# A change to a kernel

A Trainium2 kernel in raw Bass. Each change is traced through the code before it is run; then its result is given, and at the end why.

## The inputs

The reference program's inputs, by name, type and shape:

~~~text
L0_attn_x: float32 [8, 1024, 256]
L0_attn_w_qkv: float32 [768, 256]
L0_attn_w_proj: float32 [256, 256]
L0_attn_b_proj: float32 [256]
L0_ffn_gate_w: float32 [16, 256]
L0_ffn_gate_b: float32 [16]
L0_ffn_We1: float32 [16, 256, 128]
L0_ffn_be1: float32 [16, 128]
L0_ffn_We2: float32 [16, 128, 256]
L0_ffn_be2: float32 [16, 256]
L0_ffn_We3: float32 [16, 256, 128]
L0_ffn_be3: float32 [16, 128]
L0_ffn_ws1: float32 [256, 256]
L0_ffn_bs1: float32 [256]
L0_ffn_ws2: float32 [256, 256]
L0_ffn_bs2: float32 [256]
L0_ffn_ws3: float32 [256, 256]
L0_ffn_bs3: float32 [256]
~~~

## The kernel

This version passes the check below. Parts that the changes do not touch are left out, as marked.

~~~python
from contextlib import ExitStack
import numpy as np
import concourse.bass as bass
from concourse import mybir
FP32, BF16 = mybir.dt.float32, mybir.dt.bfloat16
I32, U32 = mybir.dt.int32, mybir.dt.uint32
ALU, ACT, AX = mybir.AluOpType, mybir.ActivationFunctionType, mybir.AxisListType
P = 128
BATCHES, SEQ, C = 8, 1024, 256
TOKENS = BATCHES * SEQ
NT = SEQ // P
KC = C // P
# ... lines 13 to 39 left out
PAIRS = NT // 2
# ... lines 41 to 58 left out
def allocate(nc, ctx):
# ... lines 60 to 82 left out
    m.before = sb("before", [P, P], BF16)
# ... lines 84 to 151 left out
    m.qT_sb = m.att[:, 0:4 * C].rearrange("p (k n) -> p k n", k=2)
    m.prod_q = m.att[:, 4 * C:6 * C]
    m.g_sb = m.att[:, 6 * C:8 * C].rearrange("p (c n) -> p c n", c=KC)
    m.ctx_sb = m.att[:, 8 * C:9 * C].rearrange("p (c n) -> p c n", c=KC)
    m.ksum = m.att[:, 9 * C:10 * C]
    m.ones_f = sb("ones_f", [P, P])
    m.den = sb("den", [P, 2 * HEADS])
    m.z = sb("z", [P, 2 * HEADS])
    m.bank = [ctx.enter_context(nc.psum_tensor(f"bank{i}", [P, 512], FP32)) for i in range(8)]
    m.xs = [part.rearrange("p (i r) -> p i r", i=NT)
            for part in (m.rows[:, 0:NT * ROW], m.rows[:, NT * ROW:2 * NT * ROW], m.att[:, 0:NT * ROW],
                         m.w13[:, 0:NT * ROW], m.w13[:, NT * ROW:2 * NT * ROW])]
    spare = 2 * NT * ROW + KC * SEQ
    small = m.w13[:, spare:spare + 11 * NT]
    m.own = Names()
    m.own.stat, m.own.mv, m.own.ve, m.own.rstd, m.own.nmr = m.stat, m.mv, m.ve, m.rstd, m.nmr
    m.early = Names()
    m.early.stat = small[:, 0:6 * NT].rearrange("p (i k) -> p i k", i=NT)
    m.early.mv = small[:, 6 * NT:8 * NT].rearrange("p (i k) -> p i k", i=NT)
    m.early.ve, m.early.rstd, m.early.nmr = (small[:, k * NT:(k + 1) * NT] for k in (8, 9, 10))
    m.xnTs = [part.rearrange("p (c n) -> p c n", c=KC)
              for part in (m.xn[:, :, :].rearrange("p i c -> p (i c)"), m.xnT[:, :, :].rearrange("p c n -> p (c n)"),
                           m.w_att[:, :], m.w2[:, 0:KC * SEQ], m.w2[:, KC * SEQ:2 * KC * SEQ],
                           m.w13[:, 2 * NT * ROW:2 * NT * ROW + KC * SEQ], m.w13[:, NT * ROW:NT * ROW + KC * SEQ],
                           m.w13[:, 0:KC * SEQ])]
    m.yf = [buf[:, n * 2 * PIECE:(n + 1) * 2 * PIECE].rearrange("p (k n) -> p k n", k=2)
            for buf, count in ((m.rows, 2), (m.w13, 4)) for n in range(count)]
    def part(at, n, width):
        return m.rows[:, at:at + n * width].rearrange("p (n w) -> p n w", n=n)
    m.rin = part(0, SLOTS, ROW)
    m.rT = part(SLOTS * ROW, RB, C)
    m.rgT = part(SLOTS * ROW + RB * C, RB, P)
    m.rw13 = m.att[:, 0:RB * KC * C].rearrange("p (n w) -> p n w", n=RB)
    m.rsilu = m.att[:, RB * KC * C:RB * (KC * C + P)].rearrange("p (n w) -> p n w", n=RB)
    m.ry = m.xn
    m.table = m.att[0:1, NT * ROW:NT * ROW + 2 * TQ].bitcast(I32)
    m.gT = m.work.rearrange("p (g m n) -> p g m n", g=2, m=2)
    m.silu = sb("silu", [P, 2, HALF])
    m.kq = m.work.rearrange("p (i n) -> p i n", i=NT)
    m.ylq = m.rows[:, 0:YSLOTS * 4 * C].rearrange("p (s k n) -> p s k n", s=YSLOTS, k=2)
    m.m_sb = m.rows[:, YSLOTS * 4 * C:YSLOTS * 4 * C + KC * C].rearrange("p (c n) -> p c n", c=KC)
    m.ksum_part = m.rows[:, YSLOTS * 4 * C + KC * C:YSLOTS * 4 * C + 2 * KC * C].rearrange("p (h n) -> p h n", h=2)
# ... lines 194 to 204 stand in the diff
    if L and b < EARLY:
        return XS + b % 2
    return (b - LEAD[L]) % XS
def rows_sent(r):
    return 16 * 2 * NT * sum(buffer_of(q) == buffer_of(r) for q in range(r + 1))
def user_of(r, place):
    return max([q for q in range(r) if place(q) == place(r)], default=None)
def slots_of(r):
    return r % BATCHES % XS
def xnT_of(r):
    L, b = divmod(r, BATCHES)
    return (3, 4, 5, 6, 7, 0, 1, 2)[b] if L else b % XS
def early(r):
    return BATCHES <= r < BATCHES + EARLY
def early_in(b, step):
    e, late = divmod(b - 1 - step, 2)
    return BATCHES + e if not late and 0 <= e < EARLY else None
def part_of(n):
    if n == 0:
        return 0, "up", 0
    b, k = divmod(n - 1, 6)
    return ((b, "up", 1), (b, "up", 2), (b, "down", 0), (b, "up", 3), (b + 1, "up", 0), (b, "down", 1))[k]
def slot_uses(L, n):
    return len(range(n, TILES * (L + 1), SLOTS))
def program(nc, m, d, sem):
    s = Names()
    s.passed = sem("waits_passed")
    s.pool_steps, s.dve_steps = sem("pool_steps"), sem("dve_steps")
    s.bias_loaded, s.bias_split, s.bias_bounced = sem("bias_loaded"), sem("bias_split"), sem("bias_bounced")
    s.rows_zeroed, s.bias_placed = sem("rows_zeroed"), sem("bias_placed")
    s.x_in = [sem(f"x_in{b}") for b in range(BATCHES)]
    s.weights_in, s.experts_in, s.att_weights_in = sem("ffn_weights_in"), sem("experts_in"), sem("att_weights_in")
    s.spare_out, s.setup_done = sem("spare_out"), sem("setup_done")
    s.stats_ready, s.rstd_ready, s.nmr_ready = sem("stats_ready"), sem("rstd_ready"), sem("nmr_ready")
    s.xn_half, s.xT_ready, s.xT_copied = sem("xn_half"), sem("xT_ready"), sem("xT_copied")
    s.logits_ready, s.shift_ready, s.exp_ready = sem("logits_ready"), sem("shift_ready"), sem("exp_ready")
    s.sel_ready, s.rank_ready, s.rank_read = sem("sel_ready"), sem("rank_ready"), sem("rank_read")
    s.h1_ready, s.h3_ready, s.silu_ready = sem("h1_ready"), sem("h3_ready"), sem("silu_ready")
    s.gated_ready, s.y_ready, s.y_added = sem("gated_ready"), sem("y_ready"), sem("y_added")
    s.weights_ready, s.slots_ready, s.meta_written = sem("weights_ready"), sem("slots_ready"), sem("meta_written")
    s.pads_ready, s.padded, s.table_ready = sem("pads_ready"), sem("padded"), sem("table_ready")
    s.bs2_in, s.be2_in, s.bias_added = sem("bs2_in"), sem("be2_in"), sem("bias_added")
# ... lines 247 to 295 left out
    with nc.Block() as block:
        @block.sync
        def _(sp):
# ... lines 299 to 308 left out
            def load_rows(L):
# ... lines 310 to 313 left out
                for i in range(TILES):
                    t = L * TILES + i
                    if i == SLOTS:
                        sp.wait_ge(s.y_ready, DOWNS[L])
# ... lines 318 to 380 left out
        def _(pe):
            def transpose(r, n):
                g, c = divmod(n, KC)
                pe.wait_ge(s.xn_half, 2 * r + g + 1)
                wait(pe, s.xT_copied, 4 * r + n)
                if n == 0:
                    wait(pe, s.rank_read, r - 1)
                    if early(r):
                        pe.wait_ge(s.a_xT_copied, 4 * (2 * (r - BATCHES) + 2))
                    if r == BATCHES + EARLY:
                        pe.wait_ge(s.a_xT_copied, 4 * BATCHES)
                for j in range(4):
                    last = nc.tensor.transpose(xT_ps[:, j * P:(j + 1) * P],
                                               m.xs[buffer_of(r)][:, 4 * g + j, c * P:(c + 1) * P], m.ident[:])
                last.then_inc(s.xT_ready, 1)
# ... lines 396 to 410 left out
            def up(r, u, between):
# ... lines 412 to 418 left out
                if (r, u) in HELD_UP:
# ... lines 420 to 429 left out
            def down(r, g, between):
# ... lines 431 to 433 left out
                if (r, g) in HELD_DOWN:
# ... lines 435 to 445 left out
            def shared(L, n, between=lambda j: None):
                b, kind, k = part_of(n)
                if b == BATCHES:
                    return
                if kind == "up":
                    up(L * BATCHES + b, k, between)
                else:
                    down(L * BATCHES + b, k, between)
            def rank(r):
                ranks = ranks_of(r)
                pe.wait_ge(s.sel_ready, r + 1)
                if not early(r):
                    pe.wait_ge(s.xT_copied, 4 * (r + 1 if r % BATCHES == BATCHES - 1 else r + 2))
                nc.tensor.matmul(ranks, m.before[:], m.sel[:].rearrange("p i e -> p (i e)"), start=True, stop=False)
                for i in range(NT):
                    last = nc.tensor.matmul(ranks.rearrange("p (i e) -> p i e", e=E)[:, i + 1:, :], m.ones_b[:],
                                            m.sel[:, i:i + 1, :].to_broadcast([P, NT - i, E]),
                                            start=False, stop=i == NT - 1)
                last.then_inc(s.rank_ready, 1)
            def tables(L):
                pe.wait_ge(s.table_ready, L + 1)
                pe.wait_ge(s.rank_read, BATCHES * (L + 1))
                for n in range(4):
                    last = nc.tensor.matmul(xT_ps[:, n * P:(n + 1) * P], m.tabf[:, n:n + 1].to_broadcast([P, P]),
                                            m.ident[:], start=True, stop=True)
                last.then_inc(s.rows_ready, 1)
            def tile_biases(L):
                if L == 0:
                    pe.wait_ge(s.experts_in, 16 * len(expert_loads))
                pe.wait_ge(s.is_expert_ready, L + 1)
                for n in range(2):
                    last = nc.tensor.matmul(logits_ps[:, n * TILES:(n + 1) * TILES],
                                            m.b13[0:E, n * INTER:(n + 1) * INTER], m.is_expert[0:E, :],
                                            start=True, stop=True)
                last.then_inc(s.tile_b13_ready, 1)
            def route(L):
                for b in range(LEAD[L], BATCHES):
                    r = L * BATCHES + b
                    more = b + 1 < BATCHES
                    def gate_pair(j):
                        gate(r, 2 * j)
                        gate(r, 2 * j + 1)
                    def first_half(j):
                        if more and j % 2 == 0:
                            transpose(r + 1, j // 2)
                    def second_half(j):
                        if more and j % 2 == 0:
                            transpose(r + 1, 2 + j // 2)
                    n, end = FIRST[L][b - LEAD[L]:b - LEAD[L] + 2]
# ... lines 495 to 508 stand in the diff
                        continue
                    shared(L, n, gate_pair)
                    shared(L, n + 1)
                    shared(L, n + 2, first_half)
                    shared(L, n + 3, second_half)
                    if n + 4 < end:
                        shared(L, n + 4)
                    rank(r)
                for n in TAIL[L]:
                    shared(L, n)
                    if n == TAIL[L][2]:
                        tables(L)
                    if n == TAIL[L][4]:
                        tile_biases(L)
            def expert_at(i):
                _, (loaded,) = nc.values_load_multi_w_load_instructions(
                    m.table[0:1, i:i + 1], engines=(pe.engine,), min_val=0, max_val=(E - 1) * C,
                    skip_runtime_bounds_check_because="the table's making bounds them")
                return loaded
            def experts(L):
                pe.wait_ge(s.tile_b13_copied, L + 1)
                if L:
                    pe.wait_ge(s.experts_in, 16 * (len(expert_loads) + 2))
                pe.wait_ge(s.gated_ready, UPS[L])
                pe.wait_ge(s.y_added, DOWNS[L])
                for i in range(-2, TILES + 2):
                    t = L * TILES + i
                    if routed(i + 2):
                        a = t + 2
                        pe.wait_ge(s.rows_in[a % SLOTS], 16 * (a // SLOTS) + 16)
                        wait(pe, s.rT_copied, a - 1)
                        for c in range(KC):
                            last = nc.tensor.transpose(rT_ps[a % 2][:, c * P:(c + 1) * P],
                                                       m.rin[:, a % SLOTS, c * P:(c + 1) * P], m.ident[:])
                        last.then_inc(s.rT_ready, 1)
                    if routed(i):
                        pe.wait_ge(s.rw13_copied, t + 1)
                        pe.wait_ge(s.rT_copied, t + 1)
                        wait(pe, s.rgated_ready, t + 1 - RB)
                        for n in range(2):
                            for c in range(KC):
                                last = nc.tensor.matmul(rh_ps[t % RB][:, n * P:(n + 1) * P],
# ... lines 551 to 656 left out
            for n in HELD[0]:
                shared(0, n)
# ... lines 659 to 707 left out
            for n in HELD[1]:
                shared(1, n)
        @block.scalar
        def _(act):
# ... lines 712 to 720 left out
                for i in tiles:
                    last = nc.scalar.activation(m.xs[buffer_of(r)][:, i, 0:C], m.xres[:, b, i, :], ACT.Identity,
                                                bias=own.nmr[:, i:i + 1], scale=own.rstd[:, i:i + 1])
                    if i % PAIRS == PAIRS - 1:
                        last.then_inc(s.xn_half, 1)
            def copy_xT(r, n):
                g, c = divmod(n, KC)
                act.wait_ge(s.xT_ready, 4 * r + n + 1)
                if XS <= r < BATCHES:
                    act.wait_ge(s.h3_ready, 4 * (r - XS) + 4)
                elif r == 0:
                    act.wait_ge(s.bias_bounced, 16)
                elif r == BATCHES + EARLY:
                    act.wait_ge(s.scattered[XS + 1], rows_sent(BATCHES + 1))
                elif r == BATCHES + EARLY + 1:
                    act.wait_ge(s.scattered[XS], rows_sent(BATCHES + 2))
                if r > BATCHES + EARLY:
                    act.wait_ge(s.ay_ready, BATCHES * PAIRS)
                nc.scalar.copy(m.xnTs[xnT_of(r)][:, c, g * HALF:(g + 1) * HALF], xT_ps[:]).then_inc(s.xT_copied, 1)
            def shared(L, n):
                b, kind, u = part_of(n)
                if b == BATCHES or kind == "down":
                    return
                mi = u % 2
                act.wait_ge(s.h1_ready, 4 * (L * BATCHES + b) + u + 1)
                nc.scalar.activation(m.silu[:, mi, :], h1_ps[mi][:], ACT.Silu,
                                     bias=m.bs1[:, mi:mi + 1]).then_inc(s.silu_ready, 1)
            def exponentials(r):
                act.wait_ge(s.shift_ready, r + 1)
                nc.scalar.activation(m.ex[:], m.sh[:], ACT.Exp).then_inc(s.exp_ready, 1)
            def meta(r):
                b = r % BATCHES
                xs = m.xs[buffer_of(r)]
                act.wait_ge(s.sel_ready, r + 1)
                nc.scalar.copy(xs[:, :, C:C + 1], m.tok[:, b, :].rearrange("p (i o) -> p i o", o=1))
                nc.scalar.copy(xs[:, :, C + 1:C + 3], m.rr[:].rearrange("p k i -> p i k")).then_inc(s.meta_written, 1)
            def route(L):
                for b in range(LEAD[L], BATCHES):
                    r = L * BATCHES + b
                    more = b + 1 < BATCHES
                    n, end = FIRST[L][b - LEAD[L]:b - LEAD[L] + 2]
                    if more:
# ... lines 763 to 777 stand in the diff
                        continue
                    shared(L, n)
                    exponentials(r)
                    shared(L, n + 1)
                    if more:
                        copy_xT(r + 1, 0)
                    shared(L, n + 2)
                    if more:
                        copy_xT(r + 1, 1)
                        copy_xT(r + 1, 2)
                    shared(L, n + 3)
                    if more:
                        copy_xT(r + 1, 3)
                    if n + 4 < end:
                        shared(L, n + 4)
                    meta(r)
                for n in TAIL[L]:
                    shared(L, n)
            w13 = m.w13[:].rearrange("p (c n) -> p c n", c=KC)
            def expert_at(i):
                _, (loaded,) = nc.values_load_multi_w_load_instructions(
                    m.table[0:1, i:i + 1], engines=(act.engine,), min_val=0, max_val=(E - 1) * C,
                    skip_runtime_bounds_check_because="the table's making bounds them")
                return loaded
            def experts(L):
                act.wait_ge(s.tile_b13_copied, L + 1)
                act.wait_ge(s.experts_in, 16 * (len(expert_loads) + 2 * L))
                for i in range(-2, TILES):
                    t = L * TILES + i
                    if routed(i + 2):
                        a = t + 2
                        act.wait_ge(s.rT_ready, a + 1)
                        wait(act, s.rh_ready, a + 1 - RB)
                        nc.scalar.copy(m.rT[:, a % RB, :], rT_ps[a % 2][:, 0:C]).then_inc(s.rT_copied, 1)
                        nc.scalar.copy(m.rw13[:, a % RB, :].rearrange("p (c n) -> p c n", c=KC),
                                       w13[:, :, bass.ds(expert_at(i + 2), C)]).then_inc(s.rw13_copied, 1)
                    if routed(i):
                        act.wait_ge(s.rh_ready, t + 1)
                        wait(act, s.rgated_ready, t + 1 - RB)
                        nc.scalar.activation(m.rsilu[:, t % RB, :], rh_ps[t % RB][:, 0:P], ACT.Silu,
                                             bias=m.tile_b13[:, 0, i:i + 1]).then_inc(s.rsilu_ready, 1)
            def weigh(b, tiles, y):
                for k in range(2):
# ... lines 821 to 824 left out
            def weigh_routed(b, h):
                n = PAIRS * b + h
                act.wait_ge(s.routed_in[n % YSLOTS], 16 * (n // YSLOTS + 1))
                weigh(b, range(2 * h, 2 * h + 2), m.ylq[:, n % YSLOTS]).then_inc(s.weighted, 1)
            def weigh_final(n):
                b, h = divmod(n, PIECES)
                act.wait_ge(s.f_loaded[n % FSLOTS], 16 * (n // FSLOTS + 1))
                weigh(b, range(h * NT // PIECES, (h + 1) * NT // PIECES), m.yf[n % FSLOTS]).then_inc(s.f_weighted, 1)
            def a_normalise(b, tiles):
                act.wait_ge(s.a_nmr_ready, b + 1)
                wait(act, s.g_ready, b)
                for i in tiles:
                    last = nc.scalar.activation(m.xn[:, i, :], m.xres[:, b, i, :], ACT.Identity,
                                                bias=m.nmr[:, i:i + 1], scale=m.rstd[:, i:i + 1])
                    if i % PAIRS == PAIRS - 1:
                        last.then_inc(s.a_xn_half, 1)
            def a_copy_xT(b, n):
                g, c = divmod(n, KC)
                act.wait_ge(s.a_xT_ready, 4 * b + n + 1)
                wait(act, s.q_ready, PAIRS * b)
                if b == 0:
                    act.wait_ge(s.h3_ready, 4 * BATCHES)
                nc.scalar.copy(m.xnT[:, c, g * HALF:(g + 1) * HALF], axT_of(b, n)[:]).then_inc(s.a_xT_copied, 1)
            def relu_k(b, i):
                act.wait_ge(s.k_ready, NT * b + i + 1)
                wait(act, s.qT_ready, PAIRS * (b - 1) + i // 2 + 1)
                if b == 0:
                    act.wait_ge(s.y_ready, PAIRS * BATCHES)
                nc.scalar.activation(m.kq[:, i, :], k_ps[i % 2][:, 0:C], ACT.Relu).then_inc(s.k_copied, 1)
            def relu_q(b, p):
                act.wait_ge(s.q_ready, PAIRS * b + p + 1)
                act.wait_ge(s.g_ready, b + 1)
                act.wait_ge(s.ksum_ready, 2 * b + 2)
                nc.scalar.activation(m.kq[:, 2 * p:2 * p + 2, :].rearrange("p t n -> p (t n)"), q_ps[p % 2][:],
                                     ACT.Relu).then_inc(s.q_copied, 1)
            def copy_qT(b, p):
                act.wait_ge(s.qT_ready, PAIRS * b + p + 1)
                wait(act, s.ay_ready, PAIRS * b + p - 1)
                nc.scalar.copy(m.qT_sb[:, p % 2, :], q_ps[p % 2][:]).then_inc(s.qT_copied, 1)
            act.dma_start(m.xres[:, 0, :, :].rearrange("p j c -> p (j c)"),
                          d.x.rearrange("b (p j) c -> b p (j c)", p=P)[0]).then_inc(s.x_in[0], 16)
            for dst, src in ffn_loads:
                act.dma_start(dst, src).then_inc(s.weights_in, 16)
            normalise(0)
            for n in range(4):
                copy_xT(0, n)
# ... lines 871 to 880 stand in the diff
            for b in range(BATCHES):
                more = b + 1 < BATCHES
                fresh, ranked = early_in(b, 0), early_in(b, 1)
                def early_copy(n):
                    if fresh is not None:
                        copy_xT(fresh, n)
                for i in range(NT):
                    relu_k(b, i)
                    if more and i % 2 == 0:
                        weigh_routed(b + 1, i // 2)
                    if fresh is not None and 3 <= i < 7:
                        normalise(fresh, range(2 * i - 6, 2 * i - 4))
                early_copy(0)
                act.wait_ge(s.g_ready, b + 1)
                for c in range(KC):
                    nc.scalar.copy(m.g_sb[:, c, :], gram_ps[c][:, 0:C]).then_inc(s.g_copied, 1)
                early_copy(1)
                relu_q(b, 0)
                act.wait_ge(s.ksum_spread, b + 1)
                nc.scalar.copy(m.ksum, ctx_ps[:, 0:C]).then_inc(s.ksum_copied, 1)
                early_copy(2)
                relu_q(b, 1)
                early_copy(3)
                following = (lambda tiles: a_normalise(b + 1, tiles)) if more else (
                    lambda tiles: normalise(BATCHES + EARLY, tiles))
                following(range(0, 4))
                relu_q(b, 2)
                following(range(4, 6))
                relu_q(b, 3)
                following(range(6, 8))
                act.wait_ge(s.mixer_ready, b + 1)
                nc.scalar.copy(m.m_sb.rearrange("p c n -> p (c n)"), g_ps[:]).then_inc(s.mixer_copied, 1)
                for p in range(PAIRS):
                    copy_qT(b, p)
                    if more:
                        a_copy_xT(b + 1, p)
                    else:
                        copy_xT(BATCHES + EARLY, p)
                    if fresh is not None and p == 1:
                        exponentials(fresh)
                if ranked is not None:
                    meta(ranked)
            route(1)
            experts(1)
            for n in range(BATCHES * PIECES):
                if n < len(HELD[1]):
                    shared(1, HELD[1][n])
                weigh_final(n)
        @block.vector
        def _(dve):
# ... lines 931 to 997 left out
            def route_work(r):
                L, b = divmod(r, BATCHES)
                ahead = b + 2 < BATCHES and r != BATCHES + EARLY
                if b > LEAD[L] + 1:
# ... lines 1002 to 1068 left out
                ch.then(TT(m.nt[:], m.carry[:], m.region0[:], ALU.subtract))
                yield
                ch.then(nc.vector.tensor_scalar(m.ci[:], m.nt[:], float(P - 1), None, ALU.add))
                ch.then(nc.vector.tensor_scalar(m.cs[:], m.ci[:], 7, None, ALU.arith_shift_right))
                ch.then(nc.vector.tensor_copy(m.nt[:], m.cs[:]))
                yield
                ch.did(nc.vector.tensor_scalar(m.delta[:], m.nt[:], float(-P), float(REGION), ALU.mult, ALU.add))
                a, b_, step = m.nt, m.inc_a, 1
                while step < E:
                    ch.did(nc.vector.tensor_copy(b_[:, 0:step], a[:, 0:step]))
                    ch.then(TT(b_[:, step:], a[:, step:], a[:, 0:E - step], ALU.add))
                    a, b_, step = b_, (m.inc_b if b_ is m.inc_a else m.inc_a), 2 * step
                    yield
                inc = a[:].rearrange("p (o e) -> p o e", o=1).to_broadcast([P, 2, E])
                no = m.tile_no[:].rearrange("p (j o) -> p j o", o=1).to_broadcast([P, 2, E])
                ch.then(TT(m.past[:], no, inc, ALU.is_ge))
                ch.did(TR(m.tabr[:], m.past[:], AX.X, ALU.add))
                ch.then(TT(m.past_d[:], m.past[:], m.delta[:].rearrange("p (o e) -> p o e", o=1).to_broadcast([P, 2, E]),
                           ALU.mult))
                yield
                ch.did(nc.vector.tensor_scalar(m.tabf[:, 0:2], m.tabr[:], float(E - 1), float(C), ALU.min, ALU.mult))
                ch.then(TR(m.first[:], m.past_d[:], AX.X, ALU.add))
                nc.vector.scalar_tensor_tensor(m.tabf[:, 2:4], m.tile_no[:], float(P), m.first[:], ALU.mult,
                                               ALU.add).then_inc(s.table_ready, 1)
                dve.wait_ge(s.table_ready, L + 1)
                yield
            def table_rows(L):
                dve.wait_ge(s.rows_ready, L + 1)
                nc.vector.tensor_copy(m.table, xT_ps[0:1, :])
                ch.then(nc.vector.tensor_scalar(m.rev_of[:], xT_ps[:, 0:TILES], -1.0 / C, float(E), ALU.mult, ALU.add))
                nc.vector.tensor_tensor(m.is_expert[:], m.rev_of[:], m.rev_part[:, 0:1].to_broadcast([P, TILES]),
                                        ALU.is_equal).then_inc(s.is_expert_ready, 1)
            def tile_biases(L):
                dve.wait_ge(s.tile_b13_ready, L + 1)
                nc.vector.tensor_copy(m.tile_b13[:].rearrange("p n t -> p (n t)"),
                                      logits_ps[:, 0:2 * TILES]).then_inc(s.tile_b13_copied, 1)
            def gated(r, u):
                g, mi = divmod(u, 2)
                dve.wait_ge(s.h3_ready, 4 * r + u + 1)
                dve.wait_ge(s.silu_ready, 4 * r + u + 1)
                wait(dve, s.y_ready, PAIRS * (r - 1) + 2 * g + 2)
                if r == BATCHES:
                    dve.wait_ge(s.qT_ready, BATCHES * PAIRS)
# ... lines 1112 to 1118 stand in the diff
                dve.wait_ge(s.y_ready, PAIRS * r + p + 1)
                x = x_tiles(r % BATCHES, 2 * p, 2)
                nc.vector.scalar_tensor_tensor(x, y_ps[p % 2][:], 0.5, x, ALU.mult, ALU.add).then_inc(s.y_added, 1)
            def shared(L, n, work, steps):
                b, kind, k = part_of(n)
                r = L * BATCHES + b
                if b == BATCHES or kind == "up":
                    for _ in range(steps):
                        next(work, None)
                    if b < BATCHES:
                        gated(r, k)
                    return
                for j in range(2):
                    add_shared(r, 2 * k + j)
                    for _ in range(steps * j // 2, steps * (j + 1) // 2):
                        next(work, None)
            def route(L):
                for b in range(LEAD[L], BATCHES):
                    r = L * BATCHES + b
                    work = route_work(r)
                    n, end = FIRST[L][b - LEAD[L]:b - LEAD[L] + 2]
                    if b == LEAD[L]:
                        for _ in work:
                            pass
                        shared(L, n, iter(()), 0)
                        shared(L, n + 1, iter(()), 0)
                        for _ in slots(r):
                            pass
                        if L:
                            for _ in stats_work(r + 2):
                                pass
                        for j in range(n + 2, end):
                            shared(L, j, iter(()), 0)
                        if L:
                            negate_mean(r + 2)
                        continue
                    shared(L, n, work, (3 if b > LEAD[L] + 1 else 0) + (5 if b + 2 < BATCHES else 0) + 1)
                    others = end - n - 1
                    for j in range(others):
                        shared(L, n + 1 + j, work, 17 // others + 1)
                    for _ in work:
                        pass
                work = table_work(L)
                for n in TAIL[L]:
                    shared(L, n, work, 5)
# ... lines 1164 to 1208 left out
            def combine(b, h):
                n = PAIRS * b + h
                y = m.ylq[:, n % YSLOTS]
                dve.wait_ge(s.bias_added, BIASED.index(b) + 1)
                x = x_tiles(b, 2 * h, 2)
                dve.wait_ge(s.weighted, n + 1)
                ch.then(TT(x, x, y[:, 0, :], ALU.add))
                TT(x, x, y[:, 1, :], ALU.add).then_inc(s.combined, 1)
                dve.wait_ge(s.combined, n + 1)
                stats(b, range(2 * h, 2 * h + 2))
# ... lines 1219 to 1229 left out
                TT(m.ksum_part[:, h, :], m.prod_q[:, 0:C], m.prod_q[:, C:2 * C], ALU.add).then_inc(s.ksum_ready, 1)
                dve.wait_ge(s.ksum_ready, 2 * b + h + 1)
            def mask(b):
                dve.wait_ge(s.ctx_ready, b + 1)
                wait(dve, s.mixer_ready, b)
                for c in range(KC):
                    last = TT(m.ctx_sb[:, c, :], ctx_ps[:, C + c * P:C + (c + 1) * P], m.head_mask[:], ALU.mult)
                last.then_inc(s.ctx_masked, 1)
            def scale(b, p):
                dve.wait_ge(s.q_copied, PAIRS * b + p + 1)
                dve.wait_ge(s.ksum_copied, b + 1)
                q = m.kq[:, 2 * p:2 * p + 2, :]
                ch.then(TT(m.prod_q.rearrange("p (t n) -> p t n", t=2), q,
                           m.ksum.rearrange("p (o n) -> p o n", o=1).to_broadcast([P, 2, C]), ALU.mult))
                ch.then(TR(m.den[:], m.prod_q.rearrange("p (h d) -> p h d", d=HD), AX.X, ALU.add))
                ch.then(nc.vector.tensor_scalar(m.den[:], m.den[:], EPS, None, ALU.add))
                ch.then(nc.vector.reciprocal(m.z[:], m.den[:]))
                q = q.rearrange("p t (h d) -> p (t h) d", d=HD)
                TT(q, q, m.z[:].rearrange("p (h o) -> p h o", o=1).to_broadcast([P, 2 * HEADS, HD]),
                   ALU.mult).then_inc(s.q_scaled, 1)
                dve.wait_ge(s.q_scaled, PAIRS * b + p + 1)
            def add(b, p):
                dve.wait_ge(s.ay_ready, PAIRS * b + p + 1)
                x = x_tiles(b, 2 * p, 2)
                TT(x, x, ay_ps[p % 2][:], ALU.add).then_inc(s.ay_added, 1)
            nc.vector.memset(m.bias_rows[:, :].bitcast(U32), 0).then_inc(s.rows_zeroed, 1)
            dve.wait_ge(s.bias_loaded, 16)
            nc.vector.tensor_copy(bias_p[:, 0], bias_f).then_inc(s.bias_split, 1)
            dve.wait_ge(s.bias_split, 1)
            ch.then(TT(bias_r, bias_f, bias_p[:, 0], ALU.subtract))
            nc.vector.tensor_copy(bias_p[:, 1], bias_r).then_inc(s.bias_split, 1)
            dve.wait_ge(s.bias_split, 2)
            ch.then(TT(bias_f, bias_r, bias_p[:, 1], ALU.subtract))
            nc.vector.tensor_copy(bias_p[:, 2], bias_f).then_inc(s.bias_split, 1)
            ch.did(nc.vector.memset(m.ones_b[:], 1.0))
            ch.then(nc.vector.memset(m.sel[:], 0.0))
            route_stats(0)
            dve.wait_ge(s.setup_done, 1)
            ch.then(nc.vector.tensor_copy(m.carry[:], m.region0[:]))
            negate_mean(0)
            route_stats(1)
            negate_mean(1)
# ... lines 1272 to 1283 stand in the diff
            ch.then(nc.vector.tensor_copy(m.carry[:], m.region0[:]))
            work = iter(())
            for b in range(BATCHES):
                more = b + 1 < BATCHES
                fresh, ranked, following = early_in(b, 0), early_in(b, 1), early_in(b + 1, 0)
                if fresh is not None:
                    work = choices(fresh)
                if more:
                    combine(b + 1, 0)
                    if b == 1:
                        negate_mean(fresh)
                    if ranked is not None:
                        steps(work, 1)
                    combine(b + 1, 1)
                else:
                    route_stats(BATCHES + EARLY)
                if ranked is not None:
                    steps(work, 1)
                sum_keys(b, 0)
                if ranked is not None:
                    steps(work, 1)
                if more:
                    combine(b + 1, 2)
                    combine(b + 1, 3)
                    aggregate(s.a_stats_ready)
                else:
                    negate_mean(BATCHES + EARLY)
                    route_stats(BATCHES + EARLY + 1)
                sum_keys(b, 1)
                scale(b, 0)
                if more:
                    a_negate_mean(b + 1)
                mask(b)
                scale(b, 1)
                scale(b, 2)
                if fresh is not None:
                    steps(work, 1)
                add(b, 0)
                scale(b, 3)
                if ranked is not None:
                    for _ in work:
                        pass
                add(b, 1)
# ... lines 1327 to 1343 left out
            negate_mean(BATCHES + EARLY + 1)
            route(1)
            experts(1)
            for n in range(BATCHES * PIECES):
                b, h = divmod(n, PIECES)
                x, y = piece(n), m.yf[n % FSLOTS]
                if n < len(HELD[1]):
                    shared(1, HELD[1][n], iter(()), 0)
                dve.wait_ge(s.bias_added, BATCHES + BIASED.index(b) + 1)
                dve.wait_ge(s.f_weighted, n + 1)
                TT(x, x, y[:, 0, :], ALU.add).then_inc(s.f_added, 1)
                dve.wait_ge(s.f_added, 2 * n + 1)
                TT(x, x, y[:, 1, :], ALU.add).then_inc(s.f_added, 1)
        @block.gpsimd
        def _(pool):
            ch = Chain(pool, s.pool_steps)
            small = dict(allow_small_or_imprecise_dtypes=True)
            def rstd(r):
                pool.wait_ge(s.stats_ready, r + 1)
                wait(pool, s.xn_half, 2 * r)
                apart(pool, s.passed)
                own = tiles_of(r)
                nc.gpsimd.tensor_tensor(own.rstd[:, :], own.ve[:, :], m.minus_half[:], ALU.pow).then_inc(s.rstd_ready, 1)
            def a_rstd(b):
                pool.wait_ge(s.a_stats_ready, b + 1)
                wait(pool, s.a_xn_half, 2 * b)
                apart(pool, s.passed)
                nc.gpsimd.tensor_tensor(m.rstd[:], m.ve[:], m.minus_half[:], ALU.pow).then_inc(s.a_rstd_ready, 1)
            def let_through(L, n, half):
                b, kind, k = part_of(n)
                r = L * BATCHES + b
                if kind == "up":
                    pool.wait_ge((s.h1_ready, s.h3_ready)[half], 4 * r + k + 1)
                else:
                    pool.wait_ge(s.y_ready, PAIRS * r + 2 * k + half + 1)
            def send(r, k, i):
                nc.gpsimd.indirect_dma_start(
                    out=d.xg, out_offset=bass.IndirectOffsetOnAxis(ap=m.slots[:, slots_of(r), k, i:i + 1], axis=0),
                    in_=m.xs[buffer_of(r)][:, i, :], in_offset=None).then_inc(s.scattered[buffer_of(r)], 16)
            def scatter(r, k):
                L, b = divmod(r, BATCHES)
                n = FIRST[L][b - LEAD[L]]
# ... lines 1386 to 1392 stand in the diff
                for j in range(2 * NT):
                    if j < NT:
                        pool.wait_ge(s.k_ready, NT * b + j + 1)
                    elif j < NT + PAIRS:
                        pool.wait_ge(s.q_ready, PAIRS * b + j - NT + 1)
                    else:
                        pool.wait_ge(s.qT_ready, PAIRS * b + j - NT - PAIRS + 1)
                    apart(pool, s.passed)
                    send(r, j // NT, j % NT)
                    if b == BATCHES - 1 and j == 3:
                        rstd(BATCHES + EARLY)
                    if b == BATCHES - 1 and j == NT - 1:
                        rstd(BATCHES + EARLY + 1)
                    if b < BATCHES - 1 and j == NT - 1:
                        a_rstd(b + 1)
            def route(L):
                for b in range(LEAD[L], BATCHES):
                    r = L * BATCHES + b
                    pool.wait_ge(s.meta_written, r + 1)
                    pool.wait_ge(s.slots_ready, r + 1)
                    if b > LEAD[L]:
                        let_through(L, FIRST[L][b - LEAD[L] + 1], 0)
                    apart(pool, s.passed)
                    scatter(r, 0)
                    if r == BATCHES + EARLY:
                        rstd(r + 2)
                    elif b + 3 < BATCHES:
                        rstd(r + 3)
                    scatter(r, 1)
                    if r == BATCHES + EARLY:
                        rstd(r + 3)
            def add_bias(L, j):
                b, j = BIASED[j // (2 * NT)], j % (2 * NT)
                c = j % 2 * P
                x = m.xres[:, b, j // 2, c:c + P]
                last = nc.gpsimd.tensor_tensor(x, x, m.half_bs2[:, c:c + P], ALU.add)
                if j == 2 * NT - 1:
                    last.then_inc(s.bias_added, 1)
            def experts(L):
                for i in range(TILES):
                    t = L * TILES + i
                    n = t % SLOTS
# ... lines 1435 to 1441 left out
                    if i == 0:
                        pool.wait_ge(s.y_added, DOWNS[L])
# ... lines 1444 to 1566 left out
~~~

## The check

Each version is built for the chip and then run in the instruction-level simulator with its race detector on. The run must end, and the outputs must be finite and agree with the reference within bounds. A version can fail by a data race, a semaphore race, a deadlock, NaN or inf, wrong values, a read of memory that it has not written, or a refusal by the build. The simulator fills memory that was never written with NaN and refuses most reads of bytes that still belong to an earlier tile. The race detector takes semaphore waits and drains, with what follows from them, as order. Queue order serves between TensorE's matmuls and transposes, except in the row-tile case below; on another engine it does not order a compute instruction's write after an earlier compute instruction's read, whatever the distance. It also counts as data races, when nothing orders them, two engines on one PSUM bank and 32-partition quadrant, reads included; two matmuls from different row tiles of one tiling mode into one bank and quadrant; and two Pool instructions in which different Q7 cores both read or both write the same 16 partitions, the cores being counted from each operand's start partition. A wait on an engine's compute instruction covers its earlier compute instructions. Most reads of SBUF or PSUM bytes last written under another tensor's name are refused, padding included.

## Change 1, to the kernel above

~~~diff
--- before.py
+++ after.py
@@ -194,11 +194,11 @@
     return m
 PARTS = 6 * BATCHES + 1
 LEAD = (0, EARLY)
-FIRST = ((0, 5, 9, 14, 18, 23, 27, 32, 37), (0, 5, 9, 14, 18, 23))
-HELD = ((44, 46, 48), (35, *range(37, PARTS)))
+FIRST = ((0, 3, 8, 13, 17, 22, 27, 31, 35), (0, 5, 9, 14, 18, 23))
+HELD = ((41, 43, 44, 45, 46, 48), (35, *range(37, PARTS)))
 TAIL = tuple(tuple(n for n in range(FIRST[L][-1], PARTS) if n not in HELD[L]) for L in range(LAYERS))
-UPS, DOWNS = (4 * 7 + 2, 4 * 14), (PAIRS * 7 + 2, PAIRS * 14)
-HELD_UP, HELD_DOWN = ((7, 2), (14, 0)), ((7, 1), (14, 0))
+UPS, DOWNS = (4 * 7, 4 * 14), (PAIRS * 7, PAIRS * 14)
+HELD_UP, HELD_DOWN = ((7, 0), (14, 0)), ((7, 0), (14, 0))
 BIASED = (7, 6, 0, 1, 2, 3, 4, 5)
 def buffer_of(r):
     L, b = divmod(r, BATCHES)
@@ -495,14 +495,8 @@
                     if b == LEAD[L]:
                         if L == 0:
                             gate_tiles(r, range(NT))
-                        if L:
-                            shared(L, n, first_half)
-                            shared(L, n + 1, second_half)
-                        else:
-                            shared(L, n)
-                            shared(L, n + 1)
-                            for j in range(4):
-                                transpose(r + 1, j)
+                        shared(L, n, first_half)
+                        shared(L, n + 1, second_half)
                         rank(r)
                         for j in range(n + 2, end):
                             shared(L, j)
@@ -763,15 +757,12 @@
                         normalise(r + 1)
                     if b == LEAD[L]:
                         exponentials(r)
-                        if L:
-                            copy_xT(r + 1, 0)
+                        copy_xT(r + 1, 0)
                         shared(L, n)
-                        if L:
-                            copy_xT(r + 1, 1)
-                            copy_xT(r + 1, 2)
+                        copy_xT(r + 1, 1)
+                        copy_xT(r + 1, 2)
                         shared(L, n + 1)
-                        for j in range(3 if L else 0, 4):
-                            copy_xT(r + 1, j)
+                        copy_xT(r + 1, 3)
                         meta(r)
                         for j in range(n + 2, end):
                             shared(L, j)
@@ -871,10 +862,12 @@
             act.wait_ge(s.weights_in, 16 * len(ffn_loads))
             route(0)
             experts(0)
-            for n in HELD[0]:
+            for n in (41, 43, 44):
                 shared(0, n)
-            for h in range(PAIRS):
+            for h in range(3):
                 weigh_routed(0, h)
+            shared(0, 46)
+            weigh_routed(0, 3)
             a_normalise(0, range(NT))
             for n in range(4):
                 a_copy_xT(0, n)
@@ -1112,7 +1105,7 @@
                 nc.vector.scalar_tensor_tensor(m.gT[:, g, mi, :], h3_ps[mi][:], m.bs3[:, mi:mi + 1], m.silu[:, mi, :],
                                                ALU.add, ALU.mult).then_inc(s.gated_ready, 1)
             def add_shared(r, p):
-                if r == BATCHES - 1 and p == 2:
+                if r == BATCHES - 1 and p == 0:
                     dve.wait_ge(s.bias_added, 1)
                 if r == 2 * BATCHES - 2 and p == 0:
                     dve.wait_ge(s.bias_added, BATCHES + 2)
@@ -1272,12 +1265,19 @@
             dve.wait_ge(s.weights_in, 16 * len(ffn_loads))
             route(0)
             experts(0)
-            for n in HELD[0]:
+            def held(n):
                 shared(0, n, iter(()), 0)
-            for h in range(PAIRS):
-                combine(0, h)
+            for n in (41, 43, 44):
+                held(n)
+            combine(0, 0)
+            held(45)
+            combine(0, 1)
+            combine(0, 2)
+            held(46)
+            combine(0, 3)
             aggregate(s.a_stats_ready)
             a_negate_mean(0)
+            held(48)
             def steps(work, count):
                 for _ in range(count):
                     next(work, None)
@@ -1386,7 +1386,7 @@
                 for i in range(NT):
                     send(r, k, i)
                     if i == 3:
-                        let_through(L, n + ((3, 6) if b == LEAD[L] else (1, 3))[k], k)
+                        let_through(L, n + ((3, 5) if b == LEAD[L] else (1, 3))[k], k)
             def early_scatter(r, b):
                 pool.wait_ge(s.meta_written, r + 1)
                 pool.wait_ge(s.slots_ready, r + 1)
~~~

### Trace

1. The diff in order.
   - `FIRST[0]`, `HELD[0]`, `UPS`, `DOWNS`, `HELD_UP`, `HELD_DOWN`: which shared part runs where in layer 0, and the thresholds before the experts.
   - PE lead batch: transposes of r+1 into `xT_ps` now sit inside parts n and n+1 in layer 0 too.
   - ACT lead batch: `copy_xT(r + 1, ...)` is spread the same way.
   - ACT after `experts(0)`: parts 41, 43, 44, then three `weigh_routed`, part 46, and the fourth.
   - `add_shared`: the `bias_added` wait moves from p == 2 to p == 0.
   - DVE after `experts(0)`: held parts are mixed with `combine`, and part 48 comes after `a_negate_mean(0)`.
   - Pool `scatter`: the lead offset for k=1 goes from 6 to 5, in both layers.

2. Part bookkeeping. By `part_of`, 41 = (7, up, 0), 43 = up 1, 44 = up 2, 45 = (7, down, 0), 46 = up 3, 47 = (8, up, 0), which is skipped, and 48 = (7, down, 1). `HELD[0]` is exactly all of batch 7. `TAIL[0]` becomes 35, 36, 37, 38, 39, 40, 42, 47. Before the experts the ups number 4·7 = 28 and the adds PAIRS·7 = 28, matching `UPS[0]` and `DOWNS[0]`. The first held up is (7,0) and the first held down is (7,0), matching `HELD_UP` and `HELD_DOWN`. In layer 1, part 35 is (6, up, 0), so (14,0) stays right. The bodies under the `HELD_UP` and `HELD_DOWN` tests are left out.

3. Lead batch r=0: can PE and ACT wait on each other?
   - PE runs gates(0), then part 0. `transpose(1, 0)` needs `xT_copied` 4 and `xn_half` 3; the preamble copies and `normalise(r + 1)` give both. `transpose(1, 1)` needs `xT_copied` 5.
   - ACT does `exponentials(0)`, `copy_xT(1, 0)`, then silu of part 0, so 5 arrives without h1.
   - In part 1, transpose 2 needs 6 and transpose 3 needs 7. ACT issues copies 1 and 2 before silu of part 1, and copy 2 needs only `xT_ready` 7.
   - Copy 3 then gives 8, which `rank(0)` awaits.
   - `exponentials(0)` needs `shift_ready` from DVE, which drains `work` before part 0; its logits precede part 0.
   The chain closes.

4. Can `copy_xT(r + 1, 0)` wait for an up not yet issued? It needs `h3_ready` 4·(r+1−XS)+4. The buffer list and early slots point to XS = 3. That up is part 6(r−2)+4 and must lie at or before `FIRST[r]+1`. For r=2: 4 ≤ 9. r=3: 10 ≤ 14. r=4: 16 ≤ 18. r=5: 22 ≤ 23. r=6: 28 ≤ 28. The last is tight, but PE issues part 28 before the transposes inside part 29, and ACT reaches the copy after part 28's silu. It closes for every batch.

5. DVE pacing. Spans are 3, 5, 5, 4, 5, 5, 4, 4; others is 4 or 3, giving 5 or 6 steps each. At b=1, part 3 is (0, down, 0): `add_shared` waits for `y_ready`, which PE gives from gated 0 and 1, already issued. ACT meanwhile waits for `shift_ready`; DVE reaches it in the steps before `gated(0, 3)`, whose silu is later on ACT. The last loop `for _ in work` drains the rest. In the tail, PE runs `tables(0)` after part 37. DVE can take 5 steps each in 35, 36, 37 and 5 more before gating 38, so 20 before it can block, the same as the old 37 to 40. The kinds up, down, up, up, down equal layer 1's 23 to 27. Where DVE calls `table_rows` is left out.

6. Pool. At b=0, k=0 waits for part 3, `y_ready` 1; k=1 for part 5 = (1, up, 0), `h3_ready` 5. `rstd(3)` comes before the second wait, and part 5 needs only r=2's normalised rows, whose statistics are handled earlier. In layer 1, part 5 gives `h3_ready` 4·9+1 = 37, on the first part of the next batch, earlier than part 6. `let_through(0, 35, 0)` waits for h1 of (6,0), not held. No cycle appears.

7. Bias. Can Pool's `add_bias` on batch 7 meet DVE's add? Pool first waits for `y_added` 28; DVE's first add to batch 7 now waits for `bias_added` 1, incremented after the 16 pieces of batch 7. Both directions are ordered.

8. Held section, operands. r=7 reads `xnTs[1]`, `m.xnT`; experts reuse `m.xn` as `ry`, last needed by r=6, whose ups are covered by 28. `gated(7, 0)` waits for `y_ready` 26, and `relu_k(0, ·)` waits for `y_ready` 32 before rewriting `m.work`. `a_copy_xT` waits for `h3_ready` 32 before overwriting `m.xnT`.

9. Held section, order. PE: ups 0, 1, 2, down 0, up 3, down 1. DVE: gates 0, 1, 2, `combine(0, 0)` (needs ACT's weigh 0, which follows silu 2), adds 29 and 30, combines 1 and 2, gate 3 (silu from ACT after weigh 2), combine 3, statistics, adds 31 and 32. PE's down 1 needs gates 2 and 3 and adds 29 and 30, all earlier on DVE. ACT's `a_normalise(0)` needs `a_nmr_ready` 1, given before part 48. No cycle.

10. What guarded the y banks? Formerly the adds of part 48 preceded `a_negate_mean(0)`, so `a_nmr_ready`, then `a_xn_half`, ordered PE's attention writes after DVE's reads of `y_ps`. Now `held(48)` reads `y_ps[0]` and `y_ps[1]` after that signal. Could PE's first attention transposes or key matmuls write those banks meanwhile? The PSUM page of the Trainium skill makes a TensorE write and a VectorE read on one bank and quadrant a collision. The bank assignment of `axT_of`, `k_ps`, `q_ps` and any `y_added` wait in PE's attention are left out. Several printed handovers carry an explicit wait at their first use (`y_added, DOWNS[L]`, `h3_ready, 4 * BATCHES`, `y_ready, PAIRS * BATCHES`), but none printed covers this one. It stays open.

11. The later `combine(7, ·)` rereads the x written by part 48. DVE waits on its own `combined` after part 48 in between, and a wait on an engine's compute instruction covers its earlier compute instructions. The write is ordered.

12. Weighing. The counts, pacing, bias wait and held order all close. The riskiest new access is DVE's read of `y_ps` in `held(48)` beside attention's first PE writes; if unguarded it is a bank race, and only unseen lines could decide it. No printed line shows a fault, so the forecast is a pass, with a data race as the main alternative.

Verdict before the run: it passes the check (chance of passing: 63 in 100).

### Result

The version passed the check. It also gave the right result on a Trainium2 chip.

## Why change 1 passed

A near version deadlocked:

~~~text
DeadlockException: Deadlock detected!
simulate(): machine quiescent with 34 timeline(s) still parked — deadlock:
  core 0 I-103: parked on SemWait { wait: SyncWait { sync_type: semaphore, id: 142, ant_name: Some("pads_ready"), wait_mode: sem_ge_imm, wait_value: Some(1), wait_reg: None }, receive_overhead_ns: 0 }
  core 0 I-14555: parked on SemWait { wait: SyncWait { sync_type: semaphore, id: 134, ant_name: Some("h3_ready"), wait_mode: sem_ge_imm, wait_value: Some(20), wait_reg: None }, receive_overhead_ns: 8 }
[cut]
~~~

From that version to this one:

~~~diff
--- before.py
+++ after.py
@@ -195,5 +195,5 @@
 PARTS = 6 * BATCHES + 1
 LEAD = (0, EARLY)
-FIRST = ((0, 3, 8, 12, 16, 21, 25, 30, 34), (0, 5, 9, 14, 18, 23))
+FIRST = ((0, 3, 8, 13, 17, 22, 27, 31, 35), (0, 5, 9, 14, 18, 23))
 HELD = ((41, 43, 44, 45, 46, 48), (35, *range(37, PARTS)))
 TAIL = tuple(tuple(n for n in range(FIRST[L][-1], PARTS) if n not in HELD[L]) for L in range(LAYERS))
~~~

The easiest place to break was the distance between a batch's first shared part and the up that `copy_xT` waits for. On ACT, the first branch in `copy_xT`, `if XS <= r < BATCHES: act.wait_ge(s.h3_ready, 4 * (r - XS) + 4)`, stands before each of the request's copies, copy 0 included. For request 7, with XS inferred as 3 from the buffer list, that is 20: part 28, `(4, "up", 3)`.

The near version had FIRST[0][6] = 25. ACT runs parts 25 and 26, then stops at `copy_xT(r + 1, 0)`. PE runs 25 and 26 and, inside part 27, reaches `transpose(7, 1)`, which needs `xT_copied` 29, the increment of that very copy. Part 28 lies behind it, so neither moves. The message prints `h3_ready` with wait value 20, as computed. The instruction parked on `pads_ready` is likely a consequence.

The passing `FIRST` starts that batch at 27. ACT and PE both pass part 28 before the copy and the transposes inside part 29. This batch stands at 28 against 28, and the other batches also hold: 4 against 9, 10 against 14, 16 against 18, and 22 against 23. That a wait must be met by something issued ahead of any instruction waiting on it follows from the code; the message confirms the stuck semaphore.

The trace in hindsight. The forecast was right. Step 4 decided it: it derived the bound, recounted here as correct, and named batch 6, "28 ≤ 28", as tight; the near version's start of 25 gives 28 against 26. Step 10 rested on left-out lines: the bank assignments and PE's attention waits. The result settles for this version that no collision with `held(48)` was reported by the detector, though the guarding line remains unprinted. Step 2 left the bodies under `HELD_UP` and `HELD_DOWN` open, and step 5 left `table_rows`' call open; the pass shows no hang or race there. Step 4 took XS = 3 from the buffer list, and the message's 20 agrees.

To carry over. When a schedule table such as `FIRST` moves, recompute for every batch which part supplies each cross-engine wait, and check that PE issues that part before it waits on the engine that is waiting for it.
